# Start-up reordering of the DLRM tower kernel: first table loaded and split in two parts, input DMA order, Vector-engine prologue order and PE warm-up length

A Trainium2 kernel in raw Bass, reviewed for correctness before it was run.

## The reference

~~~python
import numpy as np
import jax
import jax.numpy as jnp
def _softmax(x, axis=-1):
    return jax.nn.softmax(x, axis=axis)
def _gelu(x):
    return jax.nn.gelu(x, approximate=True)
def _silu(x):
    return jax.nn.silu(x)
def _sigmoid(x):
    return jax.nn.sigmoid(x)
def _layernorm(x, axis=-1, eps=1e-05):
    m = jnp.mean(x, axis=axis, keepdims=True)
    v = jnp.var(x, axis=axis, keepdims=True)
    return (x - m) / jnp.sqrt(v + eps)
def _scatter_add(tgt, idx, src, axis=0):
    return tgt.at[idx].add(src)
def _segment_sum(src, seg, n):
    return jax.ops.segment_sum(src, seg, n)
kernel_name = 'mk_dlrm_tower_d1_rec_r8_40f16d'
def setup_inputs(seed: int=0):
    np.random.seed(seed)
    _w = jnp.asarray
    def _rec_inputs():
        import jax
        import jax.numpy as jnp
        _tk = jax.random.key(seed)
        ids = jnp.stack([jax.random.randint(jax.random.fold_in(_tk, 200 + f), (512,), 0, v, jnp.int32) for f, v in enumerate([1000, 12500, 1250, 1000, 125000, 1250, 12500, 1000, 1000, 1250, 1250, 12500, 1250, 1000, 12500, 1250, 1250, 1000, 12500, 1000, 1250, 1250, 12500, 1250, 12500, 12500])], axis=1)
        tbl_0 = 0.05 * jax.random.normal(jax.random.fold_in(_tk, 500 + 0), (1000, 128), jnp.float32)
        tbl_1 = 0.05 * jax.random.normal(jax.random.fold_in(_tk, 500 + 1), (12500, 128), jnp.float32)
        tbl_2 = 0.05 * jax.random.normal(jax.random.fold_in(_tk, 500 + 2), (1250, 128), jnp.float32)
        tbl_3 = 0.05 * jax.random.normal(jax.random.fold_in(_tk, 500 + 3), (1000, 128), jnp.float32)
        tbl_4 = 0.05 * jax.random.normal(jax.random.fold_in(_tk, 500 + 4), (125000, 128), jnp.float32)
        tbl_5 = 0.05 * jax.random.normal(jax.random.fold_in(_tk, 500 + 5), (1250, 128), jnp.float32)
        tbl_6 = 0.05 * jax.random.normal(jax.random.fold_in(_tk, 500 + 6), (12500, 128), jnp.float32)
        tbl_7 = 0.05 * jax.random.normal(jax.random.fold_in(_tk, 500 + 7), (1000, 128), jnp.float32)
        tbl_8 = 0.05 * jax.random.normal(jax.random.fold_in(_tk, 500 + 8), (1000, 128), jnp.float32)
        tbl_9 = 0.05 * jax.random.normal(jax.random.fold_in(_tk, 500 + 9), (1250, 128), jnp.float32)
        tbl_10 = 0.05 * jax.random.normal(jax.random.fold_in(_tk, 500 + 10), (1250, 128), jnp.float32)
        tbl_11 = 0.05 * jax.random.normal(jax.random.fold_in(_tk, 500 + 11), (12500, 128), jnp.float32)
        tbl_12 = 0.05 * jax.random.normal(jax.random.fold_in(_tk, 500 + 12), (1250, 128), jnp.float32)
        tbl_13 = 0.05 * jax.random.normal(jax.random.fold_in(_tk, 500 + 13), (1000, 128), jnp.float32)
        tbl_14 = 0.05 * jax.random.normal(jax.random.fold_in(_tk, 500 + 14), (12500, 128), jnp.float32)
        tbl_15 = 0.05 * jax.random.normal(jax.random.fold_in(_tk, 500 + 15), (1250, 128), jnp.float32)
        tbl_16 = 0.05 * jax.random.normal(jax.random.fold_in(_tk, 500 + 16), (1250, 128), jnp.float32)
        tbl_17 = 0.05 * jax.random.normal(jax.random.fold_in(_tk, 500 + 17), (1000, 128), jnp.float32)
        tbl_18 = 0.05 * jax.random.normal(jax.random.fold_in(_tk, 500 + 18), (12500, 128), jnp.float32)
        tbl_19 = 0.05 * jax.random.normal(jax.random.fold_in(_tk, 500 + 19), (1000, 128), jnp.float32)
        tbl_20 = 0.05 * jax.random.normal(jax.random.fold_in(_tk, 500 + 20), (1250, 128), jnp.float32)
        tbl_21 = 0.05 * jax.random.normal(jax.random.fold_in(_tk, 500 + 21), (1250, 128), jnp.float32)
        tbl_22 = 0.05 * jax.random.normal(jax.random.fold_in(_tk, 500 + 22), (12500, 128), jnp.float32)
        tbl_23 = 0.05 * jax.random.normal(jax.random.fold_in(_tk, 500 + 23), (1250, 128), jnp.float32)
        tbl_24 = 0.05 * jax.random.normal(jax.random.fold_in(_tk, 500 + 24), (12500, 128), jnp.float32)
        tbl_25 = 0.05 * jax.random.normal(jax.random.fold_in(_tk, 500 + 25), (12500, 128), jnp.float32)
        _rk = jax.random.fold_in(_tk, 7)
        r_dense_output = -0.000520686 + 1.00062 * jax.random.normal(jax.random.fold_in(_rk, 101), (512, 128), jnp.float32)
        W_top1 = 0.0405887 * jax.random.normal(jax.random.fold_in(_tk, 801), (607, 512), jnp.float32)
        W_top2 = 0.0441942 * jax.random.normal(jax.random.fold_in(_tk, 802), (512, 256), jnp.float32)
        W_top3 = 0.0625 * jax.random.normal(jax.random.fold_in(_tk, 803), (256, 1), jnp.float32)
        b_top1 = jnp.zeros((512,), jnp.float32)
        b_top2 = jnp.zeros((256,), jnp.float32)
        return (r_dense_output, ids, tbl_0, tbl_1, tbl_2, tbl_3, tbl_4, tbl_5, tbl_6, tbl_7, tbl_8, tbl_9, tbl_10, tbl_11, tbl_12, tbl_13, tbl_14, tbl_15, tbl_16, tbl_17, tbl_18, tbl_19, tbl_20, tbl_21, tbl_22, tbl_23, tbl_24, tbl_25, W_top1, b_top1, W_top2, b_top2, W_top3)
    r_dense_output, ids, tbl_0, tbl_1, tbl_2, tbl_3, tbl_4, tbl_5, tbl_6, tbl_7, tbl_8, tbl_9, tbl_10, tbl_11, tbl_12, tbl_13, tbl_14, tbl_15, tbl_16, tbl_17, tbl_18, tbl_19, tbl_20, tbl_21, tbl_22, tbl_23, tbl_24, tbl_25, W_top1, b_top1, W_top2, b_top2, W_top3 = _rec_inputs()
    def _L0_rec_setup():
        import jax, jax.numpy as jnp
        import numpy as np
        B, NUM_SPARSE, D = (2048, 26, 128)
        key = jax.random.key(seed)
        k1, k2 = jax.random.split(key)
        dense_output = jax.random.normal(k1, (B, D), dtype=jnp.float32)
        embeddings = jax.random.normal(k2, (B, NUM_SPARSE, D), dtype=jnp.float32)
        return {'dense_output': dense_output, 'embeddings': embeddings}
    _L0_rec_all = _L0_rec_setup()
    _L0_rec_in = {k: v for k, v in _L0_rec_all.items() if k in ()}
    del _L0_rec_all
    return {'r_dense_output': r_dense_output, 'ids': ids, 'tbl_0': tbl_0, 'tbl_1': tbl_1, 'tbl_2': tbl_2, 'tbl_3': tbl_3, 'tbl_4': tbl_4, 'tbl_5': tbl_5, 'tbl_6': tbl_6, 'tbl_7': tbl_7, 'tbl_8': tbl_8, 'tbl_9': tbl_9, 'tbl_10': tbl_10, 'tbl_11': tbl_11, 'tbl_12': tbl_12, 'tbl_13': tbl_13, 'tbl_14': tbl_14, 'tbl_15': tbl_15, 'tbl_16': tbl_16, 'tbl_17': tbl_17, 'tbl_18': tbl_18, 'tbl_19': tbl_19, 'tbl_20': tbl_20, 'tbl_21': tbl_21, 'tbl_22': tbl_22, 'tbl_23': tbl_23, 'tbl_24': tbl_24, 'tbl_25': tbl_25, 'W_top1': W_top1, 'b_top1': b_top1, 'W_top2': W_top2, 'b_top2': b_top2, 'W_top3': W_top3}
def reference(r_dense_output, ids, tbl_0, tbl_1, tbl_2, tbl_3, tbl_4, tbl_5, tbl_6, tbl_7, tbl_8, tbl_9, tbl_10, tbl_11, tbl_12, tbl_13, tbl_14, tbl_15, tbl_16, tbl_17, tbl_18, tbl_19, tbl_20, tbl_21, tbl_22, tbl_23, tbl_24, tbl_25, W_top1, b_top1, W_top2, b_top2, W_top3):
    import jax
    import jax.numpy as jnp
    def _L0_rec_ref(dense_output, embeddings):
        import jax, jax.numpy as jnp
        import numpy as np
        B, NUM_SPARSE, D = (2048, 26, 128)
        combined = jnp.concatenate([dense_output[:, None, :], embeddings], axis=1)
        interactions = jnp.einsum('bfd,bgd->bfg', combined, combined)
        F = combined.shape[1]
        iu, ju = jnp.triu_indices(F, k=1)
        interactions_flat = interactions[:, iu, ju]
        return jnp.concatenate([dense_output, interactions_flat], axis=1)
    e = jnp.stack([tbl_0[ids[:, 0]], tbl_1[ids[:, 1]], tbl_2[ids[:, 2]], tbl_3[ids[:, 3]], tbl_4[ids[:, 4]], tbl_5[ids[:, 5]], tbl_6[ids[:, 6]], tbl_7[ids[:, 7]], tbl_8[ids[:, 8]], tbl_9[ids[:, 9]], tbl_10[ids[:, 10]], tbl_11[ids[:, 11]], tbl_12[ids[:, 12]], tbl_13[ids[:, 13]], tbl_14[ids[:, 14]], tbl_15[ids[:, 15]], tbl_16[ids[:, 16]], tbl_17[ids[:, 17]], tbl_18[ids[:, 18]], tbl_19[ids[:, 19]], tbl_20[ids[:, 20]], tbl_21[ids[:, 21]], tbl_22[ids[:, 22]], tbl_23[ids[:, 23]], tbl_24[ids[:, 24]], tbl_25[ids[:, 25]]], axis=1)
    z = _L0_rec_ref(r_dense_output, e)
    z = z.reshape(z.shape[0], -1)
    h = jnp.concatenate([z, r_dense_output], axis=1)
    h = jnp.maximum(h @ W_top1 + b_top1, 0.0)
    h = jnp.maximum(h @ W_top2 + b_top2, 0.0)
    y = h @ W_top3
    return y
_drawn_inputs = setup_inputs
def setup_inputs(seed=0):
    import zlib
    import numpy as np
    out = dict(_drawn_inputs(seed))
    spreads = {'b_top1': (0.0, 0.1), 'b_top2': (0.0, 0.1)}
    factors = {}
    for name, (base, spread) in spreads.items():
        noise = np.random.default_rng([zlib.crc32(name.encode()), seed]).standard_normal(out[name].shape)
        drawn = base * np.exp(spread * noise) if base else spread * noise
        out[name] = jnp.asarray(drawn.astype(out[name].dtype))
    for name, factor in factors.items():
        out[name] = (out[name] * factor).astype(out[name].dtype)
    return out
~~~

## The kernel before

This version passed the check below.

~~~python
from contextlib import ExitStack
import concourse.bass as bass
from concourse import mybir
F32 = mybir.dt.float32
F32R = mybir.dt.float32r
BF16 = mybir.dt.bfloat16
I32 = mybir.dt.int32
ALU = mybir.AluOpType
ACT = mybir.ActivationFunctionType
P = 128
D = 128
BATCH = 512
TILES = BATCH // P
ROWS = [1000, 12500, 1250, 1000, 125000, 1250, 12500, 1000, 1000, 1250, 1250, 12500, 1250, 1000, 12500, 1250, 1250,
        1000, 12500, 1000, 1250, 1250, 12500, 1250, 12500, 12500]
TABLES = len(ROWS)
SLOTS = 32
USED = TABLES + 1
H1, H2 = 512, 256
HOT_FROM = [(0, 0), (3, 0), (7, 0), (8, 0), (13, 0), (17, 0), (19, 0), (2, 0)]
ONEHOT = [f for f, _ in HOT_FROM]
FROM = [t * P for _, t in HOT_FROM]
NHOT = len(ONEHOT)
ORDER = ONEHOT + [f for f in range(TABLES) if f not in ONEHOT]
HOT_IN = [sum(first <= t for _, first in HOT_FROM) for t in range(TILES)]
TP = 125
DEPTH = [ROWS[f] // TP for f in ONEHOT]
DEPTHS = (8, 10)
MAXDEPTH = max(DEPTHS)
BY_SCALAR = 1
HOT_BEFORE = [sum(d - BY_SCALAR for d in DEPTH[:j]) for j in range(NHOT + 1)]
SLOT_FEATURE = [0] + [1 + f for f in ORDER]
QUAD = 4
ROW_UNITS = [[range(q, min(q + QUAD, TABLES)) for q in range(HOT_IN[t], TABLES, QUAD)] for t in range(TILES)]
GROUPS = P // QUAD
CHUNK = 8
CHUNKS = GROUPS // CHUNK
PITCH = 128
GCOLS = USED - 1
PAIRS = USED * (USED - 1) // 2
KT = 3
KP = PAIRS // KT
GRAM_BANK_TILE = TILES - 2
WARM_UP = 16
RAW_RING, SPLIT_RING, IDS_RING, HOT_RING, X_RING = 3, 2, 3, 6, 4
def packed_blocks():
    half, b = 14, 7
    blocks = [((g0, 1, ng), (f0, 0, nf)) for g0, ng, f0, nf in
              [(half, USED - half, 0, half), (b, b, 0, b), (3 * b, USED - 3 * b, half, b)]]
    for r in range(1, b):
        m = sum(1 for i in range(4) if i * b + r < USED)
        blocks.append(((r, b, m), (0, b, r)))
    return blocks
def packed_pairs():
    return [(g0 + i * gs, f0 + i * fs + j)
            for (g0, gs, ng), (f0, fs, nf) in packed_blocks() for i in range(ng) for j in range(nf)]
def schedule():
    rows = [[("rows", t, u) for u in range(len(ROW_UNITS[t]))] for t in range(TILES)]
    early = rows[0] + rows[1]
    steps = [("hot", 0, 0)]
    for j in range(1, NHOT):
        steps += [("hot", j, 0), early[j - 1]]
    steps.insert(-2, early[NHOT - 1])
    steps += early[NHOT:]
    late = 3
    for step in ("gram 0", "gram 1", "pairs 0", "turn 1", "l1 0", "pairs 1", "rows 2", "l2 0", "gram 2",
                 "turn 2", "l1 1", "l3 0", "pairs 2", rows[3][:late], "l1 2", rows[3][late:], "gram 3", "turn 3",
                 "l2 1", "l2 2", "l3 1", "pairs 3", "l1 3", "l3 2", "l2 3", "l3 3"):
        if isinstance(step, list):
            steps += step
            continue
        kind, t = step.split()
        steps += rows[int(t)] if kind == "rows" else [(kind, int(t), 0)]
        if step == "gram 0":
            steps.append(("turn", 0, 0))
    return steps
STEPS = schedule()
X_UNITS = [s for s in STEPS if s[0] in ("hot", "rows", "pairs")]
X_INDEX = {s: n for n, s in enumerate(X_UNITS)}
def banks():
    at, n = [], 0
    for kind, _, _ in STEPS:
        if kind == "gram":
            n = 0
        elif kind in ("hot", "rows", "pairs"):
            at.append(n % X_RING)
            n += 1
    return at
X_BANK = banks()
BY_VECTOR = [s[0] == "pairs" or (s[0] == "rows" and s[1] >= 2 and s[2] % 2 == 1) for s in X_UNITS]
def copies(n, by_vector):
    return BY_VECTOR[:n].count(by_vector)
def products_before(step):
    return len([s for s in STEPS[:STEPS.index(step)] if s[0] == "gram"])
def units_for(t):
    before = STEPS[:STEPS.index(("gram", t, 0))]
    return 1 + max(n for n, s in enumerate(X_UNITS) if s in before and
                   (s[0] == "hot" or s[:2] == ("rows", t) or X_BANK[n] >= 2))
def build(nc, gather_ids, hot_ids, consts, tables, dense_t, w_dense, w_dense2, w_pairs, b1, w2, b2, w3, out):
    with ExitStack() as ctx:
        def sb(name, shape, dt=F32):
            return ctx.enter_context(nc.sbuf_tensor(name, shape, dt))
        def psum(name, shape, dt=F32):
            return ctx.enter_context(nc.psum_tensor(name, shape, dt))
        def sem(name):
            return ctx.enter_context(nc.semaphore(name))
        idx = sb("idx", [P, TILES, TABLES], I32)
        ident_s = sb("ident", [P, P])
        ident = ident_s[:]
        numbers = sb("numbers", [TP, 4 * MAXDEPTH])
        row_number, minus_row_number = [
            {d: numbers[:, (i + s) * MAXDEPTH:(i + s + 1) * MAXDEPTH] for i, d in enumerate(DEPTHS)} for s in (0, 2)]
        rows = sb("rows", [P, TILES, TABLES - HOT_IN[0], D])
        raw = sb("raw", [TP, RAW_RING, MAXDEPTH, D])
        hi = sb("hi", [TP, SPLIT_RING, MAXDEPTH, D], F32R)
        lo = sb("lo", [TP, SPLIT_RING, MAXDEPTH, D], F32R)
        ids_b = sb("ids_b", [TP, IDS_RING, BATCH], I32)
        hot = sb("hot", [TP, HOT_RING, BATCH], F32R)
        hot_s = sb("hot_s", [TP, 2, BY_SCALAR, BATCH], F32R)
        distance = sb("distance", [TP, BATCH])
        zeros = sb("zeros", [P, BATCH // 2])
        dense = sb("dense", [P, BATCH])
        x_t = sb("x_t", [P, BATCH, SLOTS])
        prod = sb("prod", [P, 2, GCOLS, GROUPS])
        PW = 4 * 7 * (SLOTS + 1)
        prod_b = sb("prod_b", [P, PW])
        packed = sb("packed", [P, 2, PAIRS])
        z_t = sb("z_t", [P, 2, KT, P])
        wd = sb("wd", [P, H1])
        wd2 = sb("wd2", [P, H1])
        wds = sb("wds", [P, H1])
        wp = sb("wp", [P, KT, H1])
        w2s = sb("w2s", [P, H1 // P, H2])
        w3s = sb("w3s", [P, H2 // P])
        b2s = sb("b2s", [P, H2 // P])
        h1 = sb("h1", [P, 2, H1])
        h2 = sb("h2", [P, 2, H2])
        y = sb("y", [1, BATCH])
        ps_g = [psum(f"ps_g{i}", [P, CHUNK, PITCH]) for i in range(2)]
        ps_x = [psum(f"ps_x{i}", [P, BATCH])[:] for i in range(2)]
        ps_x += [ps_g[0][:, i * (CHUNK // 2):(i + 1) * (CHUNK // 2), :].rearrange("p c n -> p (c n)") for i in range(2)]
        ps_l23 = psum("ps_l23", [P, 512])
        ps_l1 = psum("ps_l1", [P, H1])
        ps_l23 = [ps_x[2] if t == GRAM_BANK_TILE else ps_l23[:] for t in range(TILES)]
        idx_in = sem("idx_in")
        numbers_in = sem("numbers_in")
        ident_in = sem("ident_in")
        raw_in = [sem(f"raw_in{i}") for i in range(RAW_RING)]
        ids_in = [sem(f"ids_in{i}") for i in range(IDS_RING)]
        dense_in = sem("dense_in")
        wd_in = sem("wd_in")
        wp_in = sem("wp_in")
        w2_in = sem("w2_in")
        rows_in = [[sem(f"rows_in{t}_{u}") for u in range(len(ROW_UNITS[t]))] for t in range(TILES)]
        pad_set = sem("pad_set")
        dense_set = sem("dense_set")
        ones_set = sem("ones_set")
        wd_summed = sem("wd_summed")
        hi_ready = sem("hi_ready")
        lo_ready = sem("lo_ready")
        hot_ready = sem("hot_ready")
        hot_used = sem("hot_used")
        hot_s_ready = sem("hot_s_ready")
        distance_ready = sem("distance_ready")
        zeros_set = sem("zeros_set")
        x_ready = sem("x_ready")
        x_copied = {False: sem("x_copied_by_scalar"), True: sem("x_copied_by_vector")}
        gram_ready = sem("gram_ready")
        gram_copied = sem("gram_copied")
        turned = sem("turned")
        pairs_packed = sem("pairs_packed")
        l1_ready = sem("l1_ready")
        h1_ready = sem("h1_ready")
        l2_ready = sem("l2_ready")
        h2_ready = sem("h2_ready")
        l3_ready = sem("l3_ready")
        y_ready = sem("y_ready")
        out_done = sem("out_done")
        def x_places(unit):
            kind, a, u = unit
            bank = ps_x[X_BANK[X_INDEX[unit]]]
            if kind == "hot":
                return x_t[:, FROM[a]:, 1 + a], bank[:, FROM[a]:]
            g = ROW_UNITS[a][u]
            return (x_t[:, a * P:(a + 1) * P, 1 + g[0]:1 + g[-1] + 1],
                    bank[:, 0:len(g) * P].rearrange("d (s b) -> d b s", b=P))
        NBLOCKS = len(packed_blocks())
        block = ctx.enter_context(nc.Block())
        @block.sync
        def _(sp):
            sp.dma_start(idx[:], gather_ids).then_inc(idx_in, 16)
            for j in range(NHOT):
                if j >= RAW_RING:
                    sp.wait_ge(lo_ready, j - RAW_RING + 1)
                sp.dma_start(raw[:, j % RAW_RING, 0:DEPTH[j], :],
                             tables[ONEHOT[j]].rearrange("(p k) d -> p k d", p=TP)).then_inc(raw_in[j % RAW_RING], 16)
                if j >= IDS_RING:
                    sp.wait_ge(hot_ready, HOT_BEFORE[j - IDS_RING + 1])
                    sp.wait_ge(hot_s_ready, BY_SCALAR * (j - IDS_RING + 1))
                sp.dma_start(ids_b[:, j % IDS_RING, :],
                             hot_ids[j:j + 1, :].to_broadcast([TP, BATCH])).then_inc(ids_in[j % IDS_RING], 16)
                if j == 0:
                    sp.dma_start(numbers[:], consts[0:TP, P:]).then_inc(numbers_in, 16)
                if j == 1:
                    sp.dma_start(ident_s[:], consts[:, 0:P]).then_inc(ident_in, 16)
                    sp.dma_start(dense[:], dense_t).then_inc(dense_in, 16)
                if j == NHOT - 1:
                    sp.dma_start(wd[:], w_dense).then_inc(wd_in, 16)
                    sp.dma_start(wd2[:], w_dense2).then_inc(wd_in, 16)
                    sp.dma_start(wp[0:KP, :, :], w_pairs.rearrange("(k p) n -> p k n", p=KP)).then_inc(wp_in, 16)
                    sp.dma_start(wp[KP:KP + 1, KT - 1, :], b1).then_inc(wp_in, 16)
                    sp.dma_start(w2s[:], w2.rearrange("(k p) n -> p k n", p=P)).then_inc(w2_in, 16)
                    sp.dma_start(w3s[:], w3).then_inc(w2_in, 16)
                    sp.dma_start(b2s[:], b2).then_inc(w2_in, 16)
            sp.wait_ge(y_ready, TILES)
            sp.dma_start(out, y[:]).then_inc(out_done, 16)
            sp.wait_ge(out_done, 16)
        @block.gpsimd
        def _(pool):
            pool.wait_ge(idx_in, 16)
            for t in range(TILES):
                for u, unit in enumerate(ROW_UNITS[t]):
                    for g in unit:
                        pool.indirect_dma_start(rows[:, t, g - HOT_IN[0], :], None, tables[ORDER[g]],
                                                bass.IndirectOffsetOnAxis(idx[:, t, g:g + 1], 0)
                                                ).then_inc(rows_in[t][u], 16)
        @block.tensor
        def _(pe):
            def x_bank(unit):
                n = X_INDEX[unit]
                grams = products_before(unit)
                if X_BANK[n] >= 2 and grams:
                    pe.wait_ge(gram_copied, QUAD * CHUNKS * grams)
                if X_BANK[n] in X_BANK[:n]:
                    m = max(m for m in range(n) if X_BANK[m] == X_BANK[n])
                    pe.wait_ge(x_copied[BY_VECTOR[m]], copies(m + 1, BY_VECTOR[m]))
                return ps_x[X_BANK[n]]
            def hot_rows(j):
                bank = x_bank(("hot", j, 0))
                pe.wait_ge(hi_ready, j + 1)
                pe.wait_ge(lo_ready, j + 1)
                for k in range(DEPTH[j]):
                    n, ks = HOT_BEFORE[j] + k, k - (DEPTH[j] - BY_SCALAR)
                    if ks < 0:
                        pe.wait_ge(hot_ready, n + 1)
                        one_hot = hot[:, n % HOT_RING, :]
                    else:
                        pe.wait_ge(hot_s_ready, BY_SCALAR * j + ks + 1)
                        one_hot = hot_s[:, j % 2, ks, :]
                    pe.matmul(bank[:, FROM[j]:], hi[:, j % SPLIT_RING, k, :], one_hot[:, FROM[j]:],
                              start=(k == 0), stop=False)
                    last = pe.matmul(bank[:, FROM[j]:], lo[:, j % SPLIT_RING, k, :], one_hot[:, FROM[j]:],
                                     start=False, stop=(k == DEPTH[j] - 1))
                    if ks < 0:
                        last.then_inc(hot_used, 1)
                last.then_inc(x_ready, 1)
            def gathered_rows(t, u):
                bank = x_bank(("rows", t, u))
                pe.wait_ge(ident_in, 16)
                pe.wait_ge(rows_in[t][u], 16 * len(ROW_UNITS[t][u]))
                for i, g in enumerate(ROW_UNITS[t][u]):
                    last = pe.transpose(bank[:, i * P:(i + 1) * P], rows[:, t, g - HOT_IN[0], :], ident)
                last.then_inc(x_ready, 1)
            def gram(t):
                units = units_for(t)
                for by_vector in (False, True):
                    if copies(units, by_vector):
                        pe.wait_ge(x_copied[by_vector], copies(units, by_vector))
                if t == 0:
                    pe.wait_ge(pad_set, 1)
                    pe.wait_ge(dense_set, 1)
                x = x_t[:, t * P:(t + 1) * P, :].rearrange("d (i q) s -> d i q s", q=QUAD)
                for c in range(CHUNKS):
                    n = t * CHUNKS + c
                    if n >= 2:
                        pe.wait_ge(gram_copied, QUAD * (n - 1))
                    for i in range(CHUNK):
                        last = pe.matmul(ps_g[n % 2][:, i, 0:QUAD * GCOLS],
                                         x[:, c * CHUNK + i, :, :].rearrange("d q s -> d (q s)"),
                                         x[:, c * CHUNK + i, :, 1:USED], start=True, stop=True)
                    last.then_inc(gram_ready, 1)
            def turn_pairs(t):
                bank = x_bank(("pairs", t, 0))
                pe.wait_ge(pairs_packed, NBLOCKS * (t + 1))
                for k in range(KT):
                    last = pe.transpose(bank[0:KP, k * P:(k + 1) * P], packed[:, t % 2, k * KP:(k + 1) * KP], ident)
                last.then_inc(x_ready, 1)
            def layer1(t):
                if t == 0:
                    pe.wait_ge(wd_summed, 1)
                    pe.wait_ge(wp_in, 32)
                    pe.wait_ge(ones_set, 1)
                if t >= 1:
                    pe.wait_ge(h1_ready, t)
                for k in range(-1, KT):
                    if k == 0:
                        pe.wait_ge(x_copied[True], copies(X_INDEX[("pairs", t, 0)] + 1, True))
                    for n in range(H1 // P):
                        o, cols = ps_l1[:, n * P:(n + 1) * P], slice(n * P, (n + 1) * P)
                        if k < 0:
                            pe.matmul(o, wds[:, cols], dense[:, t * P:(t + 1) * P], start=(n == 0), stop=False,
                                      skip_group_check=True)
                        else:
                            kp = KP + (k == KT - 1)
                            last = pe.matmul(o, wp[0:kp, k, cols], z_t[0:kp, t % 2, k, :], start=False,
                                             stop=(k == KT - 1), skip_group_check=True)
                last.then_inc(l1_ready, 1)
            def layer2(t):
                if t == 0:
                    pe.wait_ge(w2_in, 48)
                elif t == GRAM_BANK_TILE:
                    pe.wait_ge(gram_copied, QUAD * (CHUNKS * TILES - 1))
                else:
                    pe.wait_ge(y_ready, t - 1 if t - 1 == GRAM_BANK_TILE else t)
                pe.wait_ge(h1_ready, t + 1)
                for n in range(H2 // P):
                    for k in range(H1 // P):
                        last = pe.matmul(ps_l23[t][:, n * P:(n + 1) * P], w2s[:, k, n * P:(n + 1) * P],
                                         h1[:, t % 2, k * P:(k + 1) * P], start=(k == 0), stop=(k == H1 // P - 1))
                last.then_inc(l2_ready, 1)
            def layer3(t):
                pe.wait_ge(h2_ready, (H2 // P) * (t + 1))
                for k in range(H2 // P):
                    last = pe.matmul(ps_l23[t][0:1, 384:384 + P], w3s[:, k:k + 1], h2[:, t % 2, k * P:(k + 1) * P],
                                     start=(k == 0), stop=(k == H2 // P - 1))
                last.then_inc(l3_ready, 1)
            pe.wait_ge(zeros_set, 1)
            for _ in range(WARM_UP):
                pe.matmul(ps_l1[:], zeros[:].bitcast(BF16)[:, 0:P], zeros[:].bitcast(BF16), start=True, stop=True)
            for kind, a, u in STEPS:
                if kind == "hot":
                    hot_rows(a)
                elif kind == "rows":
                    gathered_rows(a, u)
                elif kind != "turn":
                    {"gram": gram, "pairs": turn_pairs, "l1": layer1, "l2": layer2, "l3": layer3}[kind](a)
        @block.scalar
        def _(act):
            def high_part(j):
                act.wait_ge(raw_in[j % RAW_RING], 16 * (j // RAW_RING + 1))
                if j >= SPLIT_RING:
                    act.wait_ge(x_ready, X_INDEX[("hot", j - SPLIT_RING, 0)] + 1)
                act.activation(hi[:, j % SPLIT_RING, 0:DEPTH[j], :], raw[:, j % RAW_RING, 0:DEPTH[j], :],
                               ACT.Copy).then_inc(hi_ready, 1)
            def one_hot(j):
                act.wait_ge(ids_in[j % IDS_RING], 16 * (j // IDS_RING + 1))
                if j == 0:
                    act.wait_ge(numbers_in, 16)
                for ks in range(BY_SCALAR):
                    k = DEPTH[j] - BY_SCALAR + ks
                    n = BY_SCALAR * j + ks
                    if n >= 1:
                        act.wait_ge(hot_s_ready, n)
                    act.activation(distance[:, FROM[j]:], ids_b[:, j % IDS_RING, FROM[j]:], ACT.Abs,
                                   bias=minus_row_number[DEPTH[j]][:, k:k + 1]).then_inc(distance_ready, 1)
                    act.wait_ge(distance_ready, n + 1)
                    act.activation(hot_s[:, j % 2, ks, FROM[j]:], distance[:, FROM[j]:], ACT.Relu, bias=1.0,
                                   scale=-2.0).then_inc(hot_s_ready, 1)
            def copy_x(unit):
                n = X_INDEX[unit]
                if BY_VECTOR[n]:
                    return
                act.wait_ge(x_ready, n + 1)
                to, bank = x_places(unit)
                act.activation(to, bank, ACT.Copy).then_inc(x_copied[False], 1)
            def copy_gram(t):
                if t >= 2:
                    act.wait_ge(turned, t - 1)
                for c in range(CHUNKS):
                    n = t * CHUNKS + c
                    act.wait_ge(gram_ready, n + 1)
                    for q in range(QUAD):
                        p = slice(q * SLOTS, (q + 1) * SLOTS)
                        act.activation(prod[p, t % 2, :, c * CHUNK:(c + 1) * CHUNK].rearrange("p g i -> p i g"),
                                       ps_g[n % 2][p, :, q * GCOLS:(q + 1) * GCOLS], ACT.Copy
                                       ).then_inc(gram_copied, 1)
            def relu1(t):
                act.wait_ge(l1_ready, t + 1)
                if t >= 2:
                    act.wait_ge(l2_ready, t - 1)
                act.activation(h1[:, t % 2, :], ps_l1[:], ACT.Relu).then_inc(h1_ready, 1)
            def relu2(t):
                act.wait_ge(l2_ready, t + 1)
                if t == 0:
                    act.wait_ge(w2_in, 48)
                if t >= 2:
                    act.wait_ge(l3_ready, t - 1)
                for n in range(H2 // P):
                    act.activation(h2[:, t % 2, n * P:(n + 1) * P], ps_l23[t][:, n * P:(n + 1) * P], ACT.Relu,
                                   bias=b2s[:, n:n + 1]).then_inc(h2_ready, 1)
            high_part(0)
            one_hot(0)
            high_part(1)
            one_hot(1)
            for step in STEPS:
                kind, a, u = step
                if kind in ("hot", "rows"):
                    copy_x(step)
                    if kind == "hot" and a + 2 < NHOT:
                        high_part(a + 2)
                        one_hot(a + 2)
                elif kind == "gram":
                    copy_gram(a)
                elif kind == "l1":
                    relu1(a)
                elif kind == "l2":
                    relu2(a)
        @block.vector
        def _(dve):
            def low_part(j):
                dve.wait_ge(hi_ready, j + 1)
                dve.tensor_tensor(lo[:, j % SPLIT_RING, 0:DEPTH[j], :], raw[:, j % RAW_RING, 0:DEPTH[j], :],
                                  hi[:, j % SPLIT_RING, 0:DEPTH[j], :].bitcast(F32),
                                  ALU.subtract).then_inc(lo_ready, 1)
            def one_hot(j):
                dve.wait_ge(ids_in[j % IDS_RING], 16 * (j // IDS_RING + 1))
                for k in range(DEPTH[j] - BY_SCALAR):
                    n = HOT_BEFORE[j] + k
                    if n >= HOT_RING:
                        dve.wait_ge(hot_used, n - HOT_RING + 1)
                    dve.tensor_scalar(hot[:, n % HOT_RING, FROM[j]:], ids_b[:, j % IDS_RING, FROM[j]:],
                                      row_number[DEPTH[j]][:, k:k + 1], None,
                                      ALU.is_equal).then_inc(hot_ready, 1)
            def turn_gram(t):
                dve.wait_ge(gram_copied, QUAD * CHUNKS * (t + 1))
                if t >= 1:
                    dve.wait_ge(pairs_packed, NBLOCKS * t)
                dve.transpose(prod_b[:, 0:GCOLS * SLOTS], prod[:, t % 2, :, :].rearrange("p g i -> p (g i)")
                              ).then_inc(turned, 1)
                dve.wait_ge(turned, t + 1)
                if t >= 2:
                    dve.wait_ge(x_ready, X_INDEX[("pairs", t - 2, 0)] + 1)
                at = 0
                for (g0, gs, ng), (f0, fs, nf) in packed_blocks():
                    step = gs * SLOTS + fs
                    first = (g0 - 1) * SLOTS + f0
                    base = first // step * step if step > SLOTS else first - first % SLOTS
                    v = prod_b[:, base:base + ng * step].rearrange("p (m s) -> p m s", s=step)
                    o = packed[:, t % 2, at:at + ng * nf].rearrange("p (m s) -> p m s", s=nf)
                    dve.tensor_copy(o, v[:, :, first - base:first - base + nf]).then_inc(pairs_packed, 1)
                    at += ng * nf
            def copy_z(t):
                n = X_INDEX[("pairs", t, 0)]
                dve.wait_ge(x_ready, n + 1)
                if t >= 2:
                    dve.wait_ge(l1_ready, t - 1)
                dve.tensor_copy(z_t[0:KP, t % 2, :, :],
                                ps_x[X_BANK[n]][0:KP, 0:KT * P].rearrange("p (k b) -> p k b", b=P)
                                ).then_inc(x_copied[True], 1)
            def copy_y(t):
                dve.wait_ge(l3_ready, t + 1)
                dve.tensor_copy(y[:, t * P:(t + 1) * P], ps_l23[t][0:1, 384:384 + P]).then_inc(y_ready, 1)
            def copy_x(unit):
                n = X_INDEX[unit]
                if not BY_VECTOR[n]:
                    return
                dve.wait_ge(x_ready, n + 1)
                to, bank = x_places(unit)
                dve.tensor_copy(to, bank).then_inc(x_copied[True], 1)
            dve.memset(zeros[:], 0.0).then_inc(zeros_set, 1)
            dve.memset(z_t[96:P, :, KT - 1, :], 1.0).then_inc(ones_set, 1)
            dve.memset(x_t[:, :, USED:SLOTS], 0.0).then_inc(pad_set, 1)
            dve.wait_ge(numbers_in, 16)
            dve.wait_ge(ones_set, 1)
            for j in range(NHOT):
                low_part(j)
                one_hot(j)
                if j == 0:
                    dve.wait_ge(dense_in, 16)
                    dve.tensor_copy(x_t[:, :, 0].rearrange("d (t i q) -> d t i q", t=TILES, q=QUAD),
                                    dense[:].rearrange("d (t q i) -> d t i q", t=TILES, q=QUAD)
                                    ).then_inc(dense_set, 1)
            dve.wait_ge(wd_in, 32)
            dve.tensor_tensor(wds[:], wd[:], wd2[:], ALU.add).then_inc(wd_summed, 1)
            for step in STEPS:
                kind, a, _ = step
                if kind in ("hot", "rows"):
                    copy_x(step)
                elif kind == "turn":
                    turn_gram(a)
                elif kind == "pairs":
                    copy_z(a)
                elif kind == "l3":
                    copy_y(a)
def kernel(**inputs):
    import numpy as np
    import concourse.bacc as bacc
    from concourse import mybir as mb
    from concourse.bass_utils import run_bass_kernel_spmd as run
    nc = bacc.Bacc("TRN2", target_bir_lowering=False, num_devices=1)
    ids = np.ascontiguousarray(inputs["ids"])
    w1 = np.ascontiguousarray(inputs["W_top1"])
    number = {}
    for f in range(USED):
        for g in range(f + 1, USED):
            number[f, g] = D + len(number)
    order = [number[tuple(sorted((SLOT_FEATURE[g], SLOT_FEATURE[f])))] for g, f in packed_pairs()]
    consts = np.zeros((P, P + 4 * MAXDEPTH), np.float32)
    consts[:, 0:P] = np.eye(P, dtype=np.float32)
    for i, depth in enumerate(DEPTHS):
        for p in range(TP):
            for k in range(depth):
                consts[p, P + i * MAXDEPTH + k] = p * depth + k
                consts[p, P + (i + 2) * MAXDEPTH + k] = -(p * depth + k)
    placed = ids.reshape(TILES, QUAD, GROUPS, TABLES).transpose(0, 2, 1, 3).reshape(BATCH, TABLES)
    data = {
        "gather_ids": placed[:, ORDER].reshape(TILES, P, TABLES).transpose(1, 0, 2),
        "hot_ids": placed[:, ONEHOT].T,
        "consts": consts,
        "dense_t": np.asarray(inputs["r_dense_output"]).T,
        "w_dense": w1[0:D],
        "w_dense2": w1[D + PAIRS:],
        "w_pairs": w1[order],
        "b1": np.asarray(inputs["b_top1"]).reshape(1, H1),
        "w2": inputs["W_top2"],
        "b2": np.asarray(inputs["b_top2"]).reshape(H2 // P, P).T,
        "w3": np.asarray(inputs["W_top3"]).reshape(H2 // P, P).T,
    }
    for f in range(TABLES):
        data[f"tbl_{f}"] = inputs[f"tbl_{f}"]
    arrays, ap = {}, {}
    for name, a in data.items():
        a = np.ascontiguousarray(a)
        arrays[f"in_{name}"] = a
        ap[name] = nc.dram_tensor(f"in_{name}", a.shape, mb.dt.from_np(a.dtype), kind="ExternalInput").ap()
    o = nc.dram_tensor("out_0", (1, BATCH), mb.dt.float32, kind="ExternalOutput").ap()
    build(nc, ap["gather_ids"], ap["hot_ids"], ap["consts"], [ap[f"tbl_{f}"] for f in range(TABLES)], ap["dense_t"],
          ap["w_dense"], ap["w_dense2"], ap["w_pairs"], ap["b1"], ap["w2"], ap["b2"], ap["w3"], o)
    r = run(nc, [arrays], core_ids=[0])
    return r.results[0]["out_0"].reshape(BATCH, 1)
~~~

## The change

The change shortens the time before the first one-hot matmuls can run. Table 0 is loaded, split into high and low parts and consumed in two halves, each with its own completion semaphore, while its ids and the row numbers are fetched before it. On the Vector engine the first one-hot masks are built while the table is still in flight. The ones memset and the dense copy move behind the one-hot loop, and the PE warm-up is shortened to match.

~~~diff
--- before.py
+++ after.py
@@ -26,8 +26,10 @@
 TP = 125
 DEPTH = [ROWS[f] // TP for f in ONEHOT]
 DEPTHS = (8, 10)
 MAXDEPTH = max(DEPTHS)
+PARTS = [[(0, d // 2), (d // 2, d)] if j == 0 else [(0, d)] for j, d in enumerate(DEPTH)]
+PARTS_BEFORE = [sum(len(p) for p in PARTS[:j]) for j in range(NHOT + 1)]
 BY_SCALAR = 1
 HOT_BEFORE = [sum(d - BY_SCALAR for d in DEPTH[:j]) for j in range(NHOT + 1)]
 SLOT_FEATURE = [0] + [1 + f for f in ORDER]
 QUAD = 4
@@ -40,9 +42,9 @@
 PAIRS = USED * (USED - 1) // 2
 KT = 3
 KP = PAIRS // KT
 GRAM_BANK_TILE = TILES - 2
-WARM_UP = 16
+WARM_UP = 11
 RAW_RING, SPLIT_RING, IDS_RING, HOT_RING, X_RING = 3, 2, 3, 6, 4
 def packed_blocks():
     half, b = 14, 7
     blocks = [((g0, 1, ng), (f0, 0, nf)) for g0, ng, f0, nf in
@@ -144,9 +146,9 @@
         ps_l23 = [ps_x[2] if t == GRAM_BANK_TILE else ps_l23[:] for t in range(TILES)]
         idx_in = sem("idx_in")
         numbers_in = sem("numbers_in")
         ident_in = sem("ident_in")
-        raw_in = [sem(f"raw_in{i}") for i in range(RAW_RING)]
+        raw_in = [[sem(f"raw_in{r}_{i}") for i in range(max(len(p) for p in PARTS[r::RAW_RING]))] for r in range(RAW_RING)]
         ids_in = [sem(f"ids_in{i}") for i in range(IDS_RING)]
         dense_in = sem("dense_in")
         wd_in = sem("wd_in")
         wp_in = sem("wp_in")
@@ -188,20 +190,27 @@
         block = ctx.enter_context(nc.Block())
         @block.sync
         def _(sp):
             sp.dma_start(idx[:], gather_ids).then_inc(idx_in, 16)
-            for j in range(NHOT):
+            def load_table(j):
                 if j >= RAW_RING:
-                    sp.wait_ge(lo_ready, j - RAW_RING + 1)
-                sp.dma_start(raw[:, j % RAW_RING, 0:DEPTH[j], :],
-                             tables[ONEHOT[j]].rearrange("(p k) d -> p k d", p=TP)).then_inc(raw_in[j % RAW_RING], 16)
+                    sp.wait_ge(lo_ready, PARTS_BEFORE[j - RAW_RING + 1])
+                for i, (a, b) in enumerate(PARTS[j]):
+                    sp.dma_start(raw[:, j % RAW_RING, a:b, :],
+                                 tables[ONEHOT[j]].rearrange("(p k) d -> p k d", p=TP)[:, a:b, :]
+                                 ).then_inc(raw_in[j % RAW_RING][i], 16)
+            def load_ids(j):
                 if j >= IDS_RING:
                     sp.wait_ge(hot_ready, HOT_BEFORE[j - IDS_RING + 1])
                     sp.wait_ge(hot_s_ready, BY_SCALAR * (j - IDS_RING + 1))
                 sp.dma_start(ids_b[:, j % IDS_RING, :],
                              hot_ids[j:j + 1, :].to_broadcast([TP, BATCH])).then_inc(ids_in[j % IDS_RING], 16)
-                if j == 0:
-                    sp.dma_start(numbers[:], consts[0:TP, P:]).then_inc(numbers_in, 16)
+            load_ids(0)
+            sp.dma_start(numbers[:], consts[0:TP, P:]).then_inc(numbers_in, 16)
+            load_table(0)
+            for j in range(1, NHOT):
+                load_table(j)
+                load_ids(j)
                 if j == 1:
                     sp.dma_start(ident_s[:], consts[:, 0:P]).then_inc(ident_in, 16)
                     sp.dma_start(dense[:], dense_t).then_inc(dense_in, 16)
                 if j == NHOT - 1:
@@ -236,11 +245,13 @@
                     pe.wait_ge(x_copied[BY_VECTOR[m]], copies(m + 1, BY_VECTOR[m]))
                 return ps_x[X_BANK[n]]
             def hot_rows(j):
                 bank = x_bank(("hot", j, 0))
-                pe.wait_ge(hi_ready, j + 1)
-                pe.wait_ge(lo_ready, j + 1)
                 for k in range(DEPTH[j]):
+                    for i, (a, b) in enumerate(PARTS[j]):
+                        if k == a:
+                            pe.wait_ge(hi_ready, PARTS_BEFORE[j] + i + 1)
+                            pe.wait_ge(lo_ready, PARTS_BEFORE[j] + i + 1)
                     n, ks = HOT_BEFORE[j] + k, k - (DEPTH[j] - BY_SCALAR)
                     if ks < 0:
                         pe.wait_ge(hot_ready, n + 1)
                         one_hot = hot[:, n % HOT_RING, :]
@@ -336,13 +347,15 @@
                     {"gram": gram, "pairs": turn_pairs, "l1": layer1, "l2": layer2, "l3": layer3}[kind](a)
         @block.scalar
         def _(act):
             def high_part(j):
-                act.wait_ge(raw_in[j % RAW_RING], 16 * (j // RAW_RING + 1))
                 if j >= SPLIT_RING:
                     act.wait_ge(x_ready, X_INDEX[("hot", j - SPLIT_RING, 0)] + 1)
-                act.activation(hi[:, j % SPLIT_RING, 0:DEPTH[j], :], raw[:, j % RAW_RING, 0:DEPTH[j], :],
-                               ACT.Copy).then_inc(hi_ready, 1)
+                for i, (a, b) in enumerate(PARTS[j]):
+                    act.wait_ge(raw_in[j % RAW_RING][i], 16 * len([m for m in range(j % RAW_RING, j + 1, RAW_RING)
+                                                                     if i < len(PARTS[m])]))
+                    act.activation(hi[:, j % SPLIT_RING, a:b, :], raw[:, j % RAW_RING, a:b, :],
+                                   ACT.Copy).then_inc(hi_ready, 1)
             def one_hot(j):
                 act.wait_ge(ids_in[j % IDS_RING], 16 * (j // IDS_RING + 1))
                 if j == 0:
                     act.wait_ge(numbers_in, 16)
@@ -406,16 +419,16 @@
                 elif kind == "l2":
                     relu2(a)
         @block.vector
         def _(dve):
-            def low_part(j):
-                dve.wait_ge(hi_ready, j + 1)
-                dve.tensor_tensor(lo[:, j % SPLIT_RING, 0:DEPTH[j], :], raw[:, j % RAW_RING, 0:DEPTH[j], :],
-                                  hi[:, j % SPLIT_RING, 0:DEPTH[j], :].bitcast(F32),
-                                  ALU.subtract).then_inc(lo_ready, 1)
-            def one_hot(j):
+            def low_part(j, i):
+                a, b = PARTS[j][i]
+                dve.wait_ge(hi_ready, PARTS_BEFORE[j] + i + 1)
+                dve.tensor_tensor(lo[:, j % SPLIT_RING, a:b, :], raw[:, j % RAW_RING, a:b, :],
+                                  hi[:, j % SPLIT_RING, a:b, :].bitcast(F32), ALU.subtract).then_inc(lo_ready, 1)
+            def one_hot(j, a, b):
                 dve.wait_ge(ids_in[j % IDS_RING], 16 * (j // IDS_RING + 1))
-                for k in range(DEPTH[j] - BY_SCALAR):
+                for k in range(a, b):
                     n = HOT_BEFORE[j] + k
                     if n >= HOT_RING:
                         dve.wait_ge(hot_used, n - HOT_RING + 1)
                     dve.tensor_scalar(hot[:, n % HOT_RING, FROM[j]:], ids_b[:, j % IDS_RING, FROM[j]:],
@@ -441,8 +454,10 @@
                     at += ng * nf
             def copy_z(t):
                 n = X_INDEX[("pairs", t, 0)]
                 dve.wait_ge(x_ready, n + 1)
+                if t == 0:
+                    dve.wait_ge(ones_set, 1)
                 if t >= 2:
                     dve.wait_ge(l1_ready, t - 1)
                 dve.tensor_copy(z_t[0:KP, t % 2, :, :],
                                 ps_x[X_BANK[n]][0:KP, 0:KT * P].rearrange("p (k b) -> p k b", b=P)
@@ -457,20 +472,22 @@
                 dve.wait_ge(x_ready, n + 1)
                 to, bank = x_places(unit)
                 dve.tensor_copy(to, bank).then_inc(x_copied[True], 1)
             dve.memset(zeros[:], 0.0).then_inc(zeros_set, 1)
-            dve.memset(z_t[96:P, :, KT - 1, :], 1.0).then_inc(ones_set, 1)
             dve.memset(x_t[:, :, USED:SLOTS], 0.0).then_inc(pad_set, 1)
             dve.wait_ge(numbers_in, 16)
-            dve.wait_ge(ones_set, 1)
-            for j in range(NHOT):
-                low_part(j)
-                one_hot(j)
-                if j == 0:
-                    dve.wait_ge(dense_in, 16)
-                    dve.tensor_copy(x_t[:, :, 0].rearrange("d (t i q) -> d t i q", t=TILES, q=QUAD),
-                                    dense[:].rearrange("d (t q i) -> d t i q", t=TILES, q=QUAD)
-                                    ).then_inc(dense_set, 1)
+            one_hot(0, 0, 3)
+            low_part(0, 0)
+            one_hot(0, 3, 4)
+            low_part(0, 1)
+            one_hot(0, 4, DEPTH[0] - BY_SCALAR)
+            for j in range(1, NHOT):
+                low_part(j, 0)
+                one_hot(j, 0, DEPTH[j] - BY_SCALAR)
+            dve.memset(z_t[96:P, :, KT - 1, :], 1.0).then_inc(ones_set, 1)
+            dve.wait_ge(dense_in, 16)
+            dve.tensor_copy(x_t[:, :, 0].rearrange("d (t i q) -> d t i q", t=TILES, q=QUAD),
+                            dense[:].rearrange("d (t q i) -> d t i q", t=TILES, q=QUAD)).then_inc(dense_set, 1)
             dve.wait_ge(wd_in, 32)
             dve.tensor_tensor(wds[:], wd[:], wd2[:], ALU.add).then_inc(wd_summed, 1)
             for step in STEPS:
                 kind, a, _ = step
~~~

## The check

The check is the build for the chip, then a run in the instruction-level simulator with its race detector on. The run must end, and the outputs must be finite and agree with the reference within bounds. The ways it can end:

A. it passes
B. a data race: two accesses to the same memory (SBUF, PSUM or DRAM) that nothing orders, a PSUM bank conflict among them
C. a semaphore race: a wait that different increments can meet, or an increment or clear that is not ordered with a wait and can change what the wait sees
D. deadlock or hang: instructions wait on each other for ever, whether the build finds the cycle, the simulator stops, or the run times out
E. NaN or inf turns up in an output or on the way
F. wrong values: finite, but they differ from the reference by more than the check allows
G. a read of memory that was never written or still holds another tile's data, or an access out of bounds
H. the build refuses the kernel: no space, an operand or instruction that the hardware rules do not allow, or a check of the builder such as low-precision accumulation
I. the chip stops the program with an error

## The review, before the run

**Constants.** `DEPTH` is 8 for seven tables and 10 for the last. `PARTS[0]` is `[(0,4),(4,8)]`; every other entry has one part. `PARTS_BEFORE` is 0,2,3,4,5,6,7,8,9 and `HOT_BEFORE` is 0,7,14,…,49,58.

**raw_in.** Ring slot 0 gets two semaphores, slots 1 and 2 one each.
- `raw_in[0][0]` is raised by tables 0, 3 and 6. ACT waits 16, 32 and 48, because the list counts m=0, then 0,3, then 0,3,6.
- `raw_in[0][1]` is raised once and waited at 16.
- Table 3's increment cannot meet table 0's wait. SP first waits `lo_ready >= PARTS_BEFORE[1] = 2`, which follows both halves of `hi`, which follow ACT's waits.

**raw reuse.** `load_table(j)` waits `lo_ready >= PARTS_BEFORE[j-2]`, the count after every part of table j-3. For j=3,4,5 that is 2,3,4. DVE waits on `hi_ready` before each subtract, so ACT's reads of `raw` are covered as well.

**hi and lo.** ACT and DVE each increment twice for table 0 and once per later table.
- PE waits for 1 at k=0 and 2 at k=4 of table 0, then for `PARTS_BEFORE[j]+1`, which is 3 for table 1. Depths 0–3 lie in the first part and 4–7 in the second.
- Slot 0 is rewritten by `high_part(2)` after `x_ready >= 1`. PE reaches that only after both `lo_ready` waits, so DVE's reads of `hi` are over too.
- `low_part(2,0)` waits `hi_ready >= 4` and inherits that order.
- Swapping the `x_ready` and `raw_in` waits in `high_part` changes nothing, since both must hold.

**hot ring and deadlock.** This needs the most care. DVE's table-0 order is masks 0–2, low part 0, mask 3, low part 1, masks 4–6.
- Only n=6 waits, on `hot_used >= 1`.
- PE raises that after its k=0 pair, which needs `hi_ready`, `lo_ready` and `hot_ready` at 1. All three come earlier.
- PE's wait for `lo_ready >= 2` at k=4 is met by `low_part(0,1)`, which DVE issues before n=6, so there is no cycle.
- In table 1, n=13 needs `hot_used >= 8`: seven from table 0 and one from table 1. Table 1's k=0 needs `lo_ready >= 3`, issued before `one_hot(1, …)`.
- SP blocks first at `load_table(3)`. By then tables 0–2, ids 0–2, numbers and dense are queued.

**ids and numbers.** `load_ids` keeps its ring waits: 7 masks and 1 scalar mask before slot 0 is reused. DVE waits `numbers_in` before its first mask, and ACT does so inside `one_hot(0)`.

**z_t ones.** The memset covers partitions 96–127 and `copy_z` writes 0–116, so there is a same-engine write-after-write on 96–116. The old prologue wait is replaced by `if t == 0: dve.wait_ge(ones_set, 1)` in `copy_z`, with the memset earlier in program order. Later tiles follow that wait. PE still waits `ones_set` in `layer1(0)`, so row 117 holds ones.

**Dense copy.** It writes only column 0 of `x_t`; ACT's copies write columns 1 and up and the pad writes 27–31, so no bytes overlap. The old version already ran this copy unordered with ACT's copy of hot 0. `gram(0)` waits `dense_set` and follows every hot step, so PE never needs the copy while DVE still needs PE. PE's direct reads of `dense` are ordered through `dense_set`.

**Warm-up.** Eleven matmuls with `start=True, stop=True` go to `ps_l1`. `layer1` clears that bank again with `start=(n == 0)`, so the count has no effect on values.

**Build.** The part DMAs use in-bounds slices `[125, 4, 128]` on both sides with the same dtype. One semaphore is added, and the total stays below the 256 on the core, of which some are reserved. All uses of `raw_in`, `hi_ready` and `lo_ready` have been converted, and all callers of `low_part` and DVE's `one_hot` pass the new arguments.

**Numerics.** The split arithmetic and accumulation order are unchanged.

The least trusted place is the interleaved table-0 prologue on DVE against the mid-loop waits in `hot_rows`; the counts close it.

Chances: A 94%, B 2%, C 1%, D 1%, E 0.3%, F 0.5%, G 0.4%, H 0.6%, I 0.2%.

Forecast: A

## The result

The version passed the check.

## An earlier try

An earlier version of this change failed with a semaphore race:

~~~text
SemaphoreRace: Activation (I-987) waits for semaphore $103 raw_in0 >= 16, which can be met by SP (I-55) (incremented it to 16) and also by SP (I-56) (incremented it to 32): on hardware the wait may pass after either.
~~~

From that version to this one:

~~~diff
--- before.py
+++ after.py
@@ -147,7 +147,7 @@
         idx_in = sem("idx_in")
         numbers_in = sem("numbers_in")
         ident_in = sem("ident_in")
-        raw_in = [sem(f"raw_in{i}") for i in range(RAW_RING)]
+        raw_in = [[sem(f"raw_in{r}_{i}") for i in range(max(len(p) for p in PARTS[r::RAW_RING]))] for r in range(RAW_RING)]
         ids_in = [sem(f"ids_in{i}") for i in range(IDS_RING)]
         dense_in = sem("dense_in")
         wd_in = sem("wd_in")
@@ -186,8 +186,6 @@
             g = ROW_UNITS[a][u]
             return (x_t[:, a * P:(a + 1) * P, 1 + g[0]:1 + g[-1] + 1],
                     bank[:, 0:len(g) * P].rearrange("d (s b) -> d b s", b=P))
-        def raw_parts(j, i):
-            return 16 * (sum(len(PARTS[m]) for m in range(j % RAW_RING, j, RAW_RING)) + i + 1)
         NBLOCKS = len(packed_blocks())
         block = ctx.enter_context(nc.Block())
         @block.sync
@@ -196,10 +194,10 @@
             def load_table(j):
                 if j >= RAW_RING:
                     sp.wait_ge(lo_ready, PARTS_BEFORE[j - RAW_RING + 1])
-                for a, b in PARTS[j]:
+                for i, (a, b) in enumerate(PARTS[j]):
                     sp.dma_start(raw[:, j % RAW_RING, a:b, :],
                                  tables[ONEHOT[j]].rearrange("(p k) d -> p k d", p=TP)[:, a:b, :]
-                                 ).then_inc(raw_in[j % RAW_RING], 16)
+                                 ).then_inc(raw_in[j % RAW_RING][i], 16)
             def load_ids(j):
                 if j >= IDS_RING:
                     sp.wait_ge(hot_ready, HOT_BEFORE[j - IDS_RING + 1])
@@ -353,7 +351,8 @@
                 if j >= SPLIT_RING:
                     act.wait_ge(x_ready, X_INDEX[("hot", j - SPLIT_RING, 0)] + 1)
                 for i, (a, b) in enumerate(PARTS[j]):
-                    act.wait_ge(raw_in[j % RAW_RING], raw_parts(j, i))
+                    act.wait_ge(raw_in[j % RAW_RING][i], 16 * len([m for m in range(j % RAW_RING, j + 1, RAW_RING)
+                                                                     if i < len(PARTS[m])]))
                     act.activation(hi[:, j % SPLIT_RING, a:b, :], raw[:, j % RAW_RING, a:b, :],
                                    ACT.Copy).then_inc(hi_ready, 1)
             def one_hot(j):
~~~

## Why

**The raw_in semaphores.** This place is decided by a run. SP issues the two halves of table 0 back to back, with no wait between them, so both are in flight together. In the earlier try both raised one semaphore. ACT waited for 16 and then 32, since the removed `raw_parts` gives 16 × (0 + 0 + 1) and 16 × (0 + 1 + 1).

The totals were right, yet the checker refused the first wait: 16 "can be met by SP (I-55) (incremented it to 16) and also by SP (I-56) (incremented it to 32)". Those two values identify the two halves. The Trainium skill's page "DMA: Bandwidth & Descriptors" gives the hardware reason. A DMA's engines finish independently, so early increments of a later DMA can fill the count of an earlier one.

The passing version raises `raw_in[j % RAW_RING][i]`. `raw_in[0][1]` is raised once. `raw_in[0][0]` is raised again by tables 3 and 6, but `load_table(3)` first waits `lo_ready >= PARTS_BEFORE[1]`, which is 2. Both subtractions of table 0 must be done, and they follow ACT's waits. ACT's values 16, 32 and 48 match the three raises.

**Ring reuse by part count.** `lo_ready` and `hi_ready` now count parts, not tables. `sp.wait_ge(lo_ready, PARTS_BEFORE[j - RAW_RING + 1])` gives 2, 3 and 4 for tables 3, 4 and 5. The old expression `j - RAW_RING + 1` would give 1 for table 3. That would let its load overwrite `raw` slot 0 while the second half of table 0 might still be read (not run).

PE waits for 1 at k=0 and 2 at k=4 of table 0, then for 3 at k=0 of table 1. A leftover `j + 1` would have asked for only 2 at table 1, a count table 0 alone supplies (not run).

**The interleaved Vector prologue.** In DVE's code order, masks 0 to 2, `low_part(0, 0)`, mask 3 and `low_part(0, 1)` come before masks 4 to 6. Within table 0 only mask n=6 waits on `hot_used`, for `hot_used >= 1`. PE raises that after its k=0 pair, which needs one part and one mask, both earlier in DVE's order. PE's k=4 wait for `lo_ready >= 2` is also met before n=6. Had all seven masks stood before the first `low_part`, DVE would have waited at n=6 for PE. PE would have waited at k=0 for `lo_ready >= 1`, which DVE issues later: a deadlock (not run).

**The ones in z_t.** The memset covers partitions 96 to 127 and `copy_z` writes 0 to 116, so they overlap on 96 to 116. The old wait in the prologue is replaced by `if t == 0:` / `dve.wait_ge(ones_set, 1)` in `copy_z`, and later tiles follow it in DVE's order. Partition 117 keeps its ones for the bias row, and PE waits for `ones_set` before its first `layer1`.

**The dense copy and warm-up.** The copy writes slot column 0 of `x_t`, which no other instruction writes. PE needs `dense_set` only at `gram(0)`, after all hot steps, so moving the copy behind the one-hot loop adds no cycle. Warm-up results in `ps_l1` are replaced when `layer1` starts its group with `start=(n == 0)`.

**Not settled.** No run omits the new `ones_set` wait, so the evidence does not show that the checker would have objected without it. No timing is printed, so any saving from the reordering is unknown.

## On a chip

The pass says nothing about whether eleven warm-up matmuls leave the PE array at full clock when the first one-hot matmul arrives. The Trainium skill's page "TensorE: Matmul & The Clock Gate" says the activity window is free-running and that the point of transition varies from run to run. That bears on speed; nothing shown suggests that it changes the values.

## The review in hindsight

The forecast was right. The step nearest the only failure in evidence is "`raw_in[0][1]` is raised once and waited at 16", together with "Table 3's increment cannot meet table 0's wait". With these, each of ACT's two waits on table 0's load has one possible source.

There is a real gap of emphasis. The review compared table 3 with table 0 but never said why the halves of table 0 need separate semaphores, namely that both DMAs are in flight with nothing between them. It called the hot ring the place that "needs the most care", while the earlier try broke at `raw_in`. The hot-ring trace was nevertheless sound: it placed `low_part(0,1)` before n=6 and counted `hot_used` correctly.

## What to carry to other kernels

When one DMA is split into pieces that are waited for separately, give each piece in flight its own semaphore. Correct running totals on a shared one are not enough, as the earlier try shows. One semaphore for several DMAs is sound here where the only wait is for the full sum, as with `wd_in` at 32. When parts replace whole tables, convert every wait on the affected counters, including those that guard ring reuse.
